# A change to a kernel

A Trainium2 kernel in Tile for eight cores. Each change is traced through the code before it is run; then its result is given, and at the end why.

## The inputs

From the reference program:

~~~python
kernel_name = 'mk_seq_preln_d1_jaxref_r4_8b9ab8'
~~~

The reference program's inputs, by name, type and shape, before any split over the cores:

~~~text
L0_attn_x: bfloat16 [2, 1024, 512]
L0_attn_Wq: bfloat16 [512, 64]
L0_attn_Wk: bfloat16 [512, 64]
L0_attn_Wv: bfloat16 [512, 128]
L0_attn_Wo: bfloat16 [128, 512]
L0_attn_Wb: bfloat16 [512, 64]
L0_attn_bb: bfloat16 [64]
L0_attn_Wd: bfloat16 [512, 64]
L0_attn_bd: bfloat16 [64]
L0_ffn_w1: bfloat16 [1408, 512]
L0_ffn_w2: bfloat16 [1408, 512]
L0_ffn_w3: bfloat16 [512, 1408]
~~~

## The kernel

This version passes the check below.

~~~python
import numpy as np
import ml_dtypes
from concourse import mybir
import concourse.bass as bass
from concourse.libnrt import PhysicalAddress, get_dma_mask_from_physical, logical_to_physical_core_id
A = mybir.AluOpType
F = mybir.ActivationFunctionType
ET = mybir.EngineType
BF = mybir.dt.bfloat16
F32 = mybir.dt.float32
F16 = mybir.dt.float16
I16 = mybir.dt.int16
U16 = mybir.dt.uint16
ALL8 = ("core_a", "core_b", "hbm")
EPS_LN = 1e-5
EPS_Q = 1e-8
NW = 1408 * 512
LEV = [64, 32, 16, 8, 4]
NLEV = len(LEV)
NCOL = 9
def input_shard_spec():
    return {
        "L0_attn_x": ("core_a", ("core_b", "hbm"), None),
        "L0_ffn_w1": (ALL8, None),
        "L0_ffn_w2": (ALL8, None),
        "L0_ffn_w3": (ALL8, None),
    }
def _tables():
    C = 128
    r = np.arange(C)[:, None]
    t = np.arange(C)[None, :]
    M = np.zeros((C, NCOL + 1, C), np.float32)
    M[:, 0] = -1.0 * (r <= t)
    for i, b in enumerate(LEV):
        mid = t // (2 * b) * 2 * b + b
        M[:, 1 + i] = -1.0 * np.where(t < mid, (r > t) & (r < mid), (r >= mid) & (r <= t))
    for j in range(3):
        M[:, 6 + j] = -1.0 * ((r <= t) & (r > 4 * (t // 4) + j))
    M[:, 9] = -1.0 * (r > t)
    mask = np.zeros((C, 3, C), np.float32)
    s = np.arange(C)[:, None]
    mask[:, 0] = (s // 4 == t // 4) & (s <= t)
    for i, b in ((1, 4), (2, 8)):
        mask[:, i] = (s // (2 * b) == t // (2 * b)) & (s % (2 * b) < b) & (t % (2 * b) >= b)
    return M.reshape(C, -1), mask.reshape(C, -1)
def kernel(tc, ins, outs):
    nc = tc.nc
    out = outs[0]
    G8 = [list(range(8))]
    x = ins["L0_attn_x"]
    M_np, mask_np = _tables()
    mt_d = nc.inline_tensor(M_np.astype(np.float16), name="mt")
    mk_d = nc.inline_tensor(mask_np.astype(np.float16), name="mk")
    id_d = nc.inline_tensor(np.eye(128, dtype=np.float32).astype(ml_dtypes.bfloat16), name="ident")
    cm_np = np.zeros((8, 128, 5), np.float32)
    for c in range(8):
        m = [1.0 if j < c % 4 else 0.0 for j in range(3)]
        cm_np[c, :] = [1 - m[1], 1 - m[2], m[0], m[1], m[2]]
    cm_d = nc.inline_tensor(cm_np, name="coremask")
    v, s, pe, gp, sy = nc.vector, nc.scalar, nc.tensor, nc.gpsimd, nc.sync
    with tc.sbuf_pool(name="sb", bufs=1) as sb, tc.psum_pool(name="ps", bufs=1) as ps:
        def T(shape, dt, name):
            return sb.tile(shape, dt, name=name)
        def P(tag, shape=None, dt=F32, name=None):
            return ps.tile(shape or [128, 512], dt, name=name or tag, tag=tag)
        MP = [(0, 2), (2, 6), (6, 8), (8, 11)]
        KP = [(0, 6), (6, 9), (9, 11)]
        gall = T([128, 8, 4], F32, "gall")
        sall = T([128, 8, 130], BF, "sall")
        w12all = [T([128, 8, (b - a) * 128], BF, f"w12all{i}") for i, (a, b) in enumerate(MP)]
        w3all = [T([128, 8, (b - a) * 64], BF, f"w3all{i}") for i, (a, b) in enumerate(KP)]
        land = [T([128, 8, 512], BF, "land0"), T([128, 8, 256], BF, "land1"), T([128, 8, 256], BF, "land2")]
        shared = [gall, sall] + w12all + w3all + land
        with tc.collective(replica_groups=G8, shared_outs=[t[:] for t in shared], sems=15) as cc, \
                tc.manual_schedule(engines={ET.PE, ET.Activation, ET.DVE, ET.SP, ET.Pool}):
            sem = iter(cc.sems)
            def bcast(dst, src):
                h = next(sem)
                inc = cc.remote_dma_broadcast_einops(dst[:], src, remote_sem=h, repeat="R p f -> S p R f")
                cc.wait_inc(h, inc, acquire=[dst[:]])
            s.preload_act_table_set("natural_log_exp_and_others")
            x_sb = T([128, 2, 512], BF, "x_sb")
            W3 = T([128, 3, 4, 64], BF, "W3")
            Wv = T([128, 4, 128], BF, "Wv")
            Wq = T([128, 4, 64], BF, "Wq")
            stage = T([128, 4, 64], BF, "stage_wb")
            v4 = lambda nm: ins[nm][:, :].rearrange("(p a) k -> p a k", a=4)
            w12 = [T([88, 2, 512], BF, f"w{i}s") for i in (1, 2)]
            w3s = T([128, 1408], BF, "w3s")
            Mt = T([128, 1280], F16, "Mt")
            mk = T([128, 384], F16, "mk")
            wo = T([128, 512], BF, "wo")
            cm = T([128, 5], F32, "cm")
            ident = T([128, 128], BF, "ident_sb")
            brow = T([128, 128], BF, "brow")
            bst = T([1, 64], BF, "bst")
            bdc = T([128, 1], BF, "bdc")
            top = T([128, 128], BF, "top")
            sy.dma_start(out=x_sb[:, 0, :], in_=x[0, 0:128, :])
            sy.dma_start(out=stage[:], in_=v4("L0_attn_Wb"))
            sy.dma_start(out=x_sb[:, 1, :], in_=x[0, 128:256, :])
            sy.dma_start(out=W3[:, 1], in_=v4("L0_attn_Wd"))
            sy.dma_start(out=W3[:, 2], in_=v4("L0_attn_Wk"))
            for i, nm in enumerate(("L0_ffn_w1", "L0_ffn_w2")):
                sy.dma_start(out=w12[i][:], in_=ins[nm][:, :].rearrange("(j p) d -> p j d", j=2))
            sy.dma_start(out=Wv[:], in_=v4("L0_attn_Wv"))
            sy.dma_start(out=w3s[0:64], in_=ins["L0_ffn_w3"][:, :])
            sy.dma_start(out=Mt[:], in_=mt_d[:, :])
            sy.dma_start(out=Wq[:], in_=v4("L0_attn_Wq"))
            sy.dma_start(out=wo[:], in_=ins["L0_attn_Wo"][:, :])
            pid_sp = sy.partition_id()
            sy.dma_start(out=cm[:], in_=cm_d[bass.ds(pid_sp, 1), :, :].rearrange("o p f -> (o p) f"))
            gp.dma_start(out=ident[:], in_=id_d[:, :])
            gp.dma_start(out=bst[:], in_=ins["L0_attn_bb"][:].rearrange("(o k) -> o k", o=1))
            gp.memset(brow[:], 0.0)
            gp.dma_start(out=brow[0:1, 64:128], in_=ins["L0_attn_bd"][:].rearrange("(o k) -> o k", o=1))
            gp.memset(top[:], 0.0)
            gp.memset(top[0:1, :], 1.0)
            ones = T([128, 128], BF, "ones")
            gp.memset(ones[:], 1.0)
            onesf = T([128, 128], F32, "onesf")
            gp.memset(onesf[:], 1.0)
            neg = T([128, 128], F16, "neg")
            gp.memset(neg[:], -1.0)
            gp.tensor_scalar(out=brow[0:1, 0:64], in0=bst[:], scalar1=-1.0, scalar2=None, op0=A.mult)
            for c in range(2):
                gp.dma_start(out=bdc[c * 64:(c + 1) * 64, :], in_=ins["L0_attn_bd"][:].rearrange("(k o) -> k o", o=1))
            kz = T([128, 516], BF, "kz")
            gp.memset(kz[:], 0.0)
            tl = T([128, 2], F32, "tl")
            gp.memset(tl[:], 1.0)
            gp.dma_start(out=mk[:], in_=mk_d[:, :])
            gp.dma_start(out=w3s[64:128, 0:1402], in_=ins["L0_ffn_w3"][:, 6:1408])
            bdf = T([128, 1], F32, "bdf")
            gp.tensor_copy(bdf[:], bdc[:])
            wom = T([128, 1], F32, "wom")
            woj = T([128, 512], F32, "woj")
            src, o, n = wo, 0, 256
            while n >= 32:
                gp.tensor_tensor(out=woj[:, o:o + n], in0=src[:, 0:n], in1=src[:, n:2 * n], op=A.add)
                src, o, n = woj[:, o:o + n], o + n, n // 2
            dmy = T([128, 128], BF, "dmy")
            v.memset(dmy[:], 0.0)
            epst = T([128, 1], F32, "epst")
            v.memset(epst[:], EPS_LN)
            gpart = T([128, 4], F32, "gpart")
            v.memset(gpart[:], 0.0)
            s_send = T([128, 130], BF, "s_send")
            v.memset(s_send[:, 128:130], 0.0)
            pid_v = v.partition_id()
            base_v = (pid_v // 4) * 4
            s.activation(W3[:, 0], stage[:], F.Copy, scale=-1.0)
            def fill(dst, n):
                for _ in range(n):
                    pe.matmul(dst[:, 0:128], lhsT=dmy[:], rhs=dmy[:], start=True, stop=True)
            fill(P("b4", name="DM"), 37)
            def stats(src, tag):
                st = T([128, 6], F32, "st" + tag)
                v.bn_stats(st[:], src)
                mv = T([128, 2], F32, "mv" + tag)
                return lambda: (v.bn_aggr(mv[:], st[:]), mv)[1]
            def rstd(mv, tag):
                lv = T([128, 1], F32, "lv" + tag)
                s.activation(lv[:], mv[:, 1:2], F.Ln, bias=epst[:])
                rs = T([128, 1], F32, "rs" + tag)
                s.activation(rs[:], lv[:], F.Exp, scale=-0.5)
                return rs
            xT = T([128, 4, 256], BF, "xT")
            hx = T([128, 2, 512], BF, "hx")
            tpx = [P("b3", [128, 4, 128], BF, "tpx0"), P("b7", [128, 4, 128], BF, "tpx1")]
            TM = [P(f"b{c}", name=f"TM{c}") for c in range(2)]
            KM = P("b4", name="KM")
            V = P("b2", name="V")
            def xpose(c):
                for a in range(4):
                    pe.transpose(tpx[c][:, a, :], hx[:, c, :].rearrange("p (d a) -> p a d", a=4)[:, a, :], ident[:])
            def proj(c):
                cs = slice(c * 128, (c + 1) * 128)
                for a in range(4):
                    pe.matmul(TM[c][:, 0:192], lhsT=xT[:, a, cs], rhs=W3[:, :, a, :], start=(a == 0), stop=False)
                pe.matmul(TM[c][:, 0:128], lhsT=top[:], rhs=brow[:], start=False, stop=True)
            def projv(c):
                cs = slice(c * 128, (c + 1) * 128)
                for a in range(4):
                    pe.matmul(V[:, c * 128:(c + 1) * 128], lhsT=xT[:, a, cs], rhs=Wv[:, a, :], start=(a == 0), stop=(a == 3))
            def projk(c, g, w):
                cs = slice(c * 128, (c + 1) * 128)
                o = (QP if g == 0 else V if g == 1 else KM)[c * 64:(c + 1) * 64, g * 128:(g + 1) * 128]
                for a in range(4):
                    pe.matmul(o, lhsT=w[:, a, :], rhs=xT[:, a, cs], start=(a == 0), stop=(a == 3))
            def apply(dst, src, mv, rs):
                v.tensor_scalar(out=dst, in0=src, scalar1=mv[:, 0:1], scalar2=rs[:], op0=A.subtract, op1=A.mult)
            ab = T([88, 2, 1024], BF, "ab")
            ab3 = T([64, 1408], BF, "ab3")
            def absw(dst, src):
                v.tensor_scalar(out=dst.bitcast(U16), in0=src.bitcast(U16), scalar1=0x7FFF, scalar2=None, op0=A.bitwise_and)
            raw12 = T([128, 1408], BF, "raw12")
            tpw = {}
            def wpose(i, mm=(0, 11)):
                if i < 2:
                    tp = tpw[i] = P(f"b{5 + i}", [128, 4, 176], BF, f"tpw{i}")
                    for k in range(4):
                        for j in range(2):
                            pe.transpose(tp[:, k, j * 88:(j + 1) * 88], w12[i][:, j, k * 128:(k + 1) * 128], ident[0:88, 0:88])
                else:
                    if 2 not in tpw:
                        tpw[2] = P("b6", [128, 11, 64], BF, "tpw3")
                    tp = tpw[2]
                    for m in range(*mm):
                        if m < 5:
                            pe.transpose(tp[:, m::6, :], w3s[:, m:1408:11], ident[:])
                        else:
                            pe.transpose(tp[:, 5, :], w3s[0:64, 5:1408:11], ident[0:64, 0:64])
            def wevac(i, p, f):
                a, b = MP[p]
                o = raw12[:, a * 128:b * 128].rearrange("p (q m w k) -> p w k q m", q=16, w=2, k=4)[:, i]
                f(o, tpw[i][:].rearrange("p k (q m) -> p k q m", m=11)[:, :, :, a:b])
            e = T([128, 2, 128], F32, "e")
            u = T([128, 2, 128], F32, "u")
            l = T([128, 2, 128], F32, "l")
            L = T([128, 2, 64], F16, "L")
            Lf = L[:].rearrange("p c k -> p (c k)")
            dtm = T([128, 2, 64], F32, "dtm")
            dk = T([128, 2, 64], F32, "dk")
            vsb = T([128, 2, 128], BF, "vsb")
            ek = T([128, 128], F32, "ek")
            uk = T([128, 128], F32, "uk")
            lk = T([128, 128], F32, "lk")
            def sp_u(dst, src):
                v.tensor_scalar(out=dst, in0=src, scalar1=1e18, scalar2=1.0, op0=A.min, op1=A.add)
            def sp_L(c):
                v.scalar_tensor_tensor(out=L[:, c], in0=TM[c][:, 0:64], scalar=6.0e4, in1=l[:, c, 0:64], op0=A.min, op1=A.max)
            def sp_d(c):
                v.tensor_tensor(out=dtm[:, c], in0=TM[c][:, 64:128], in1=l[:, c, 64:128], op=A.max)
            f0 = stats(x_sb[:, 0], "a0")
            mv0 = f0()
            f1 = stats(x_sb[:, 1], "a1")
            rs0 = rstd(mv0, "a0")
            mv1 = f1()
            rs1 = rstd(mv1, "a1")
            xc = T([128, 2, 512], BF, "xc")
            def centre(c, mv):
                v.tensor_scalar(out=xc[:, c], in0=x_sb[:, c], scalar1=mv[:, 0:1], scalar2=None, op0=A.subtract)
            apply(hx[:, 0], x_sb[:, 0], mv0, rs0)
            centre(0, mv0)
            xpose(0)
            wpose(0)
            apply(hx[:, 1], x_sb[:, 1], mv1, rs1)
            xpose(1)
            wpose(1)
            absw(ab[:, 0], w12[0][:].rearrange("p j d -> p (j d)"))
            s.copy(xT[:, :, 0:128], tpx[0][:])
            absw(ab[:, 1], w12[1][:].rearrange("p j d -> p (j d)"))
            GP = P("b3", name="GP")
            def magsum(i):
                src, n, k1 = (ab[:, i], 88, 8) if i < 2 else (ab3, 64, 11)
                for k in range(k1):
                    pe.matmul(GP[:, i:i + 1], lhsT=src[:, k * 128:(k + 1) * 128], rhs=ones[0:n, 0:1], start=(k == 0), stop=(k == k1 - 1))
            v.tensor_copy(xT[:, :, 128:256], tpx[1][:])
            proj(0)
            proj(1)
            for p in range(4):
                wevac(0, p, s.copy)
            wevac(1, 0, s.copy)
            absw(ab3[:], w3s[0:64])
            centre(1, mv1)
            s.activation(e[:, 0], TM[0][:, 0:128], F.Exp)
            s.activation(e[:, 1], TM[1][:, 0:128], F.Exp)
            projv(0)
            projv(1)
            sp_u(u[:, 0], e[:, 0])
            s.activation(l[:, 0], u[:, 0], F.Ln)
            sp_u(u[:, 1], e[:, 1])
            s.activation(l[:, 1], u[:, 1], F.Ln)
            for c in range(2):
                projk(c, 2, W3[:, 1])
            sp_L(0)
            sp_L(1)
            s.copy(vsb[:], V[:, 0:256].rearrange("p (c d) -> p c d", c=2))
            s.activation(ek[:], KM[:, 256:384], F.Exp, bias=bdf[:])
            wevac(1, 1, s.copy)
            magsum(0)
            magsum(1)
            sp_d(0)
            sp_d(1)
            for c in range(2):
                v.tensor_tensor(out=dk[:, c], in0=TM[c][:, 128:192], in1=dtm[:, c], op=A.mult)
            YT = {}
            def centred_x(c, h):
                b = (("b2", "b6") if c else ("b4", "b1"))[h]
                YT.setdefault(c, {})[h] = P(b, [128, 2, 128], F32, f"YT{c}{b}")
                for a in (2 * h, 2 * h + 1):
                    pe.matmul(YT[c][a // 2][:, a % 2], lhsT=xc[:, c, a * 128:(a + 1) * 128], rhs=ident[:], start=(a % 2 == 0), stop=False)
            sfx = Mt[:, 1152:1280]
            SU = P("b7", name="SU")
            pe.matmul(SU[:, 64:128], lhsT=sfx, rhs=L[:, 1, :], start=True, stop=True)
            pe.matmul(SU[:, 128:192], lhsT=sfx, rhs=L[:, 0, :], start=True, stop=True)
            pe.matmul(SU[:, 0:64], lhsT=sfx, rhs=L[:, 0, :], start=True, stop=False)
            pe.matmul(SU[:, 0:64], lhsT=neg[:], rhs=L[:, 1, :], start=False, stop=True)
            for h in range(2):
                hs = slice(h * 64, h * 64 + 64)
                pe.matmul(SU[hs, 192:193], lhsT=L[:, 0, :], rhs=neg[:, 0:1], start=True, stop=False)
                pe.matmul(SU[hs, 192:193], lhsT=L[:, 1, :], rhs=neg[:, 0:1], start=False, stop=True)
            pe.matmul(SU[64:128, 193:194], lhsT=L[:, 0, :], rhs=neg[:, 0:1], start=True, stop=True)
            DA = P("b5", name="DA")
            pe.matmul(DA[:], lhsT=Lf, rhs=Mt[:, 512:1024], start=True, stop=True)
            magsum(2)
            es = T([128, 192], F32, "es")
            s.activation(es[:], SU[:, 0:192], F.Exp)
            s.activation(s_send[:, 128:129], SU[:, 192:193], F.Exp)
            s.activation(tl[64:128, 0:1], SU[64:128, 193:194], F.Exp)
            sp_u(uk[:], ek[:])
            wevac(1, 2, v.tensor_copy)
            ks = T([128, 192], BF, "ks")
            v.tensor_tensor(out=ks[:, 0:128], in0=es[:, 0:128], in1=dk[:].rearrange("p c k -> p (c k)"), op=A.mult)
            v.tensor_tensor(out=ks[:, 128:192], in0=es[:, 128:192], in1=dk[:, 0], op=A.mult)
            s.activation(lk[:], uk[:], F.Ln)
            E = T([128, NCOL, 128], BF, "E")
            Ef = E[:].rearrange("p n t -> p (n t)")
            s.activation(Ef[:, 512:1024], DA[:], F.Exp)
            v.tensor_copy(gpart[:, 0:3], GP[:, 0:3])
            bcast(gall, gpart[:])
            dkm = T([128, 128], F32, "dkm")
            dkb = T([128, 128], BF, "dkb")
            v.scalar_tensor_tensor(out=dkm[:], in0=KM[:, 256:384], scalar=bdf[:], in1=lk[:], op0=A.add, op1=A.max)
            for c in range(2):
                projk(c, 1, W3[:, 2])
            ST = P("b1", name="ST")
            for h in range(2):
                hs = slice(h * 64, h * 64 + 64)
                for c in range(2):
                    pe.matmul(ST[hs, 0:128], lhsT=ks[:, c * 64:(c + 1) * 64], rhs=vsb[:, c, :], start=(c == 0), stop=(c == 1))
            pe.matmul(ST[64:128, 128:256], lhsT=ks[:, 128:192], rhs=vsb[:, 0, :], start=True, stop=True)
            QP = P("b3", name="QP")
            for c in range(2):
                projk(c, 0, Wq)
            qb = T([128, 128], BF, "qb")
            S0 = T([128, 128], BF, "S0")
            v.tensor_copy(s_send[:, 0:128], ST[:, 0:128])
            wevac(1, 3, s.copy)
            s.activation(woj[:, 480:512], woj[:, 448:480], F.Copy, scale=-1.0 / 512, accum_out=wom[:])
            s.copy(qb[:], QP[:, 0:128])
            GD = P("b7", name="GD")
            pe.matmul(GD[:, 128:256], lhsT=Lf, rhs=Mt[:, 1024:1152], start=True, stop=True)
            DB = P("b0", name="DB")
            pe.matmul(DB[:], lhsT=Lf, rhs=Mt[:, 0:512], start=True, stop=True)
            s.activation(Ef[:, 1024:1152], GD[:, 128:256], F.Exp)
            s.copy(S0[64:128], ST[64:128, 128:256])
            s.activation(Ef[:, 0:512], DB[:], F.Exp)
            v.tensor_tensor(out=dkb[:], in0=V[:, 128:256], in1=dkm[:], op=A.mult)
            v.tensor_copy(kz[:].rearrange("p (j s) -> p j s", s=129)[:, :, 0:128:4], dkb[:].rearrange("p (t j) -> p j t", j=4))
            centred_x(0, 0)
            centred_x(1, 0)
            GA = P("b3", name="GA")[:, 0:32]
            woc = T([128, 512], BF, "woc")
            s.activation(woc[:], wo[:], F.Identity, bias=wom[:])
            pe.matmul(GA, lhsT=onesf[:], rhs=gall[:].rearrange("p r f -> p (r f)"), start=True, stop=True)
            centred_x(0, 1)
            bcast(sall, s_send[:])
            gam = T([128, 4], F32, "gam")
            inv = T([128, 4], F32, "inv")
            raw3 = T([128, 704], BF, "raw3")
            SC, OT = {}, {}
            for c in range(2):
                SC[c] = P("b3" if c else "b5", name=f"SC{c}")
            SD = [P("b0" if c else "b7", name=f"SD{c}") for c in range(2)]
            Q = T([128, NCOL, 128], BF, "Q")
            K = T([128, NLEV, 128], BF, "K")
            def qmul(a, b):
                v.tensor_tensor(out=Q[:, a:b], in0=E[:, a:b], in1=qb[:].unsqueeze(1).to_broadcast([128, b - a, 128]), op=A.mult)
            def kmul(a, b):
                v.tensor_tensor(out=K[:, a:b], in0=E[:, 1 + a:1 + b], in1=dkb[:].unsqueeze(1).to_broadcast([128, b - a, 128]), op=A.mult)
            cp = T([128, 3], F32, "cp")
            gp.tensor_scalar(out=cp[:], in0=cm[:, 2:5], scalar1=tl[:, 0:1], scalar2=None, op0=A.mult)
            gp.tensor_tensor(out=Q[:, 8], in0=E[:, 8], in1=qb[:], op=A.mult)
            gp.tensor_tensor(out=Q[:, 0], in0=E[:, 0], in1=qb[:], op=A.mult)
            qmul(4, 8)
            kmul(3, 5)
            v.tensor_reduce(out=gam[:], in_=GA.rearrange("p (r f) -> p f r", r=8), axis=mybir.AxisListType.X, op=A.add)
            qmul(1, 4)
            v.tensor_scalar(out=inv[:], in0=gam[:], scalar1=1.0 / NW, scalar2=EPS_Q, op0=A.mult, op1=A.add)
            kmul(0, 3)
            tt = T([128, 2], F32, "tt")
            cw = T([128, 2], F32, "cw")
            Qw = T([128, 3, 128], BF, "Qw")
            v.tensor_tensor(out=tt[:], in0=sall[:, bass.ds(base_v + 1, 2), 128], in1=cm[:, 0:2], op=A.max)
            v.reciprocal(inv[:], inv[:])
            v.tensor_scalar(out=cw[:], in0=cp[:, 0:2], scalar1=tt[:, 1:2], scalar2=None, op0=A.mult)
            q12 = T([128, 176, 2, 4], I16, "q12")
            q3 = T([128, 704], I16, "q3")
            s12 = T([128, 1408], BF, "s12")
            s3 = T([128, 704], BF, "s3")
            r12 = raw12[:].rearrange("p (i w k) -> p i w k", w=2, k=4)
            q12f = q12[:].rearrange("p i w k -> p (i w k)")
            am = T([128, 2, 512], BF, "am")
            def score_a():
                for j in range(4):
                    for c in range(2):
                        rows = slice(c * 64, (c + 1) * 64)
                        rhs = qb[rows, :] if j == 3 else Q[rows, 6 + j, :]
                        pe.matmul(SC[c][:, 0:128], lhsT=kz[rows, j * 128:(j + 1) * 128], rhs=rhs, start=(j == 0), stop=(j == 3))
                for i, li in ((1, 4), (2, 3)):
                    for c in range(2):
                        rows = slice(c * 64, (c + 1) * 64)
                        pe.matmul(SC[c][:, i * 128:(i + 1) * 128], lhsT=K[rows, li, :], rhs=Q[rows, 1 + li, :], start=True, stop=True)
            def score_b():
                for li in range(3):
                    b = LEV[li]
                    for p0 in range(0, 128, 2 * b):
                        for c in range(2):
                            rows = slice(c * 64, (c + 1) * 64)
                            pe.matmul(SD[c][p0:p0 + b, p0 + b:p0 + 2 * b], lhsT=K[rows, li, p0:p0 + b], rhs=Q[rows, 1 + li, p0 + b:p0 + 2 * b], start=True, stop=True)
            def attend(c):
                for i in range(4):
                    pe.matmul(OT[c][:, 0:128], lhsT=vsb[:, c, :], rhs=am[:, c, i * 128:(i + 1) * 128], start=(c == 0 and i == 0), stop=(c == 1 and i == 3))
            def incoming():
                pe.matmul(OT[1][:, 0:128], lhsT=S0[64:128], rhs=Q[64:128, 0, :], start=True, stop=False)
                for j in (2, 1, 0):
                    for c in range(2):
                        rows = slice(c * 64, (c + 1) * 64)
                        pe.matmul(OT[c][:, 0:128], lhsT=Sl[rows, j, :], rhs=Qw[rows, j], start=False, stop=(c == 0 and j == 0))
            oT = T([128, 256], BF, "oT")
            yT = T([128, 2, 4, 128], BF, "yT")
            sq = T([128, 2, 4, 128], BF, "sq")
            rb = T([128, 2, 128], F32, "rb")
            rl = T([128, 2, 128], F32, "rl")
            x2T = T([128, 2, 4, 128], BF, "x2T")
            SS = {}
            def centred_o(c):
                for a in range(4):
                    pe.matmul(YT[c][a // 2][:, a % 2], lhsT=woc[:, a * 128:(a + 1) * 128], rhs=oT[:, c * 128:(c + 1) * 128], start=False, stop=(a % 2 == 1))
            def sq_out(c, h):
                s.activation(sq[:, c, 2 * h:2 * h + 2], YT[c][h][:], F.Square)
                v.tensor_copy(yT[:, c, 2 - 2 * h:4 - 2 * h], YT[c][1 - h][:])
            def sumsq(c, aa=(0, 4)):
                if c not in SS:
                    SS[c] = P("b3", [128, 128], F32, f"SS{c}")
                for a in range(*aa):
                    pe.matmul(SS[c][:], lhsT=ones[:], rhs=sq[:, c, a], start=(a == 0), stop=(a == 3))
            def rstd_y(c):
                s.activation(rl[:, c], SS[c][:], F.Ln, scale=1.0 / 512, bias=epst[:])
                s.activation(rb[:, c], rl[:, c], F.Exp, scale=-0.5)
            def scale_y(c):
                v.tensor_tensor(out=x2T[:, c], in0=yT[:, c], in1=rb[:, c].unsqueeze(1).to_broadcast([128, 4, 128]), op=A.mult)
            def quant_v(p):
                a, b = MP[p][0] * 16, MP[p][1] * 16
                for w in range(2):
                    v.tensor_scalar(out=q12[:, a:b, w, :], in0=r12[:, a:b, w, :], scalar1=inv[:, w:w + 1], scalar2=1.0, op0=A.mult, op1=A.min)
                quant_b(p)
            def quant_a(p):
                a, b = MP[p][0] * 16, MP[p][1] * 16
                gp.tensor_scalar(out=q12[:, a:b, 0, :], in0=r12[:, a:b, 0, :], scalar1=inv[:, 0:1], scalar2=None, op0=A.mult)
                s.activation(q12[:, a:b, 1, :], r12[:, a:b, 1, :], F.Copy, scale=inv[:, 1:2])
            def quant_b(p):
                a, b = MP[p][0] * 128, MP[p][1] * 128
                v.tensor_scalar(out=s12[:, a:b], in0=q12f[:, a:b], scalar1=1.0, scalar2=-1.0, op0=A.min, op1=A.max)
                bcast(w12all[p], s12[:, a:b])
            s.activation(Qw[:, 2], Q[:, 0], F.Copy, scale=cp[:, 2:3])
            quant_a(0)
            gp.tensor_scalar(out=Qw[:, 0], in0=Q[:, 0], scalar1=cw[:, 0:1], scalar2=tt[:, 0:1], op0=A.mult, op1=A.mult)
            s.activation(Qw[:, 1], Q[:, 0], F.Copy, scale=cw[:, 1:2])
            score_a()
            wpose(2, (0, 2))
            for c in range(2):
                fill(SD[c], 1)
            score_b()
            wpose(2, (2, 6))
            Sl = T([128, 3, 128], BF, "Sl")
            v.tensor_tensor(out=am[:, 0, 0:384], in0=SC[0][:, 0:384], in1=mk[:], op=A.mult)
            for c in range(2):
                s.copy(am[:, c, 384:512], SD[c][:, 0:128])
            quant_b(0)
            s.copy(raw3[:], tpw[2][:].rearrange("p m h -> p (m h)"))
            v.tensor_copy(Sl[:], sall[:, bass.ds(base_v, 3), 0:128])
            v.tensor_tensor(out=am[:, 1, 0:384], in0=SC[1][:, 0:384], in1=mk[:], op=A.mult)
            OT[0] = P("b5", name="OT0")
            OT[1] = P("b0", name="OT1")
            attend(0)
            incoming()
            s.copy(oT[:, 0:128], OT[0][:, 0:128])
            quant_v(1)
            attend(1)
            centred_o(0)
            centred_x(1, 1)
            s.copy(oT[:, 128:256], OT[1][:, 0:128])
            sq_out(0, 0)
            sq_out(0, 1)
            centred_o(1)
            sumsq(0, (0, 2))
            sq_out(1, 0)
            sq_out(1, 1)
            hid = T([128, 2, 11, 128], BF, "hid")
            GR = [(0, 2), (2, 4), (4, 6), (6, 8), (8, 10), (10, 11)]
            XB = [4, 1, 5, 6, 2]
            xn = [0]
            def up(c, g, raw=False, mid=None):
                m0, m1 = GR[g]
                n = m1 - m0
                X = P(f"b{XB[xn[0] % 5]}", [128, 2, 2, 128], F32, f"X{c}_{g}")
                xn[0] += 1
                for w in range(2):
                    for m in range(m0, m1):
                        pi = [i for i, (a, b) in enumerate(MP) if a <= m < b][0]
                        st8 = (MP[pi][1] - MP[pi][0]) * 8
                        wv = w12all[pi][:].rearrange("p r f -> p (r f)").rearrange("p (c s) -> p s c", s=st8)
                        if mid and (w, m) == (0, m0 + 1):
                            mid()
                        for k in range(4):
                            pe.matmul(X[:, w, m - m0, :], lhsT=wv[:, (m - MP[pi][0]) * 8 + w * 4 + k, :], rhs=(yT if raw else x2T)[:, c, k, :], start=(k == 0), stop=(k == 3))
                return X
            def gate(c, g, X, raw=False):
                m0, m1 = GR[g]
                n = m1 - m0
                sg = sb.tile([128, 2, 128], F32, name="sg", tag="sg", bufs=3)
                s.activation(sg[:, 0:n], X[:, 0, 0:n], F.Sigmoid)
                (gp if raw else v).tensor_tensor(out=hid[:, c, m0:m1, :], in0=X[:, 1, 0:n], in1=sg[:, 0:n], op=A.mult)
            def scaled(c, X):
                Xs = sb.tile([128, 2, 2, 128], F32, name="Xs", tag="Xs", bufs=4)
                v.tensor_tensor(out=Xs[:], in0=X[:], in1=rb[:, c].unsqueeze(1).unsqueeze(1).to_broadcast([128, 2, 2, 128]), op=A.mult)
                return Xs
            def zinit(c, d0, d1, b):
                Z[c, d0] = P(b, name=f"Z{c}{d0}")
                pe.matmul(Z[c, d0][:, d0 * 64:d1 * 64], lhsT=oT[:, c * 128:(c + 1) * 128], rhs=wo[:, d0 * 64:d1 * 64], start=True, stop=False)
            def down(c, d0, d1, m0=0, m1=11):
                for m in range(m0, m1):
                    pi = [i for i, (a, b) in enumerate(KP) if a <= m < b][0]
                    wv = w3all[pi][:].rearrange("p r (m d) -> p m r d", d=64)
                    pe.matmul(Z[c, d0][:, d0 * 64:d1 * 64], lhsT=hid[:, c, m, :], rhs=wv[:, m - KP[pi][0], d0:d1], start=False, stop=(m == 10))
            def settle(c, d0, d1):
                v.tensor_tensor(out=zsb[:, c, d0:d1], in0=Z[c, d0 // 64][:, d0:d1], in1=x_sb[:, c, d0:d1], op=A.add)
            zsb = T([128, 2, 512], BF, "zsb")
            Z = {}
            X = up(0, 0, True, lambda: sumsq(0, (2, 4)))
            quant_v(2)
            rstd_y(0)
            scale_y(0)
            quant_v(3)
            zinit(1, 0, 2, "b0")
            zinit(1, 2, 4, "b7")
            sumsq(1)
            rstd_y(1)
            s.preload_act_table_set("sigmoid_and_others")
            Xs = [scaled(0, X)]
            X = up(1, 0, True)
            scale_y(1)
            Xs.append(scaled(1, X))
            v.tensor_scalar(out=q3[:], in0=raw3[:], scalar1=inv[:, 2:3], scalar2=1.0, op0=A.mult, op1=A.min)
            v.tensor_scalar(out=s3[:], in0=q3[:], scalar1=-1.0, scalar2=None, op0=A.max)
            for i in range(len(KP)):
                bcast(w3all[i], s3[:, KP[i][0] * 64:KP[i][1] * 64])
            gate(0, 0, Xs[0], True)
            gate(1, 0, Xs[1], True)
            zinit(0, 0, 8, "b3")
            for c, g in ((0, 1), (0, 2), (1, 1), (0, 3), (0, 4), (0, 5)):
                gate(c, g, up(c, g))
            down(0, 0, 8)
            settle(0, 0, 512)
            for g in range(2, 6):
                gate(1, g, up(1, g))
            pieces = [(0, 0, 512, 1), (1, 0, 256, 2), (1, 256, 512, 2)]
            down(1, 0, 2, 0, 8)
            down(1, 2, 4, 0, 4)
            down(1, 0, 2, 8, 11)
            settle(1, 0, 128)
            down(1, 2, 4, 4, 11)
            settle(1, 128, 256)
            for i, b in ((2, "b5"), (3, "b3")):
                zinit(1, 2 * i, 2 * i + 2, b)
                down(1, 2 * i, 2 * i + 2)
                settle(1, 128 * i, 128 * i + 128)
            psem = list(sem)[:6]
            ov = out[:, :, :].rearrange("b t d -> (b t) d").rearrange("(r c p) d -> c p r d", c=2, p=128)
            for arm in tc.SwitchCoreId([ET.Pool, ET.SP], n=128):
                r = arm.logical % 8
                phys = [logical_to_physical_core_id(arm.logical - r + q, arm.node_id_4, trn_type="TRN2") for q in range(8)]
                masks = [get_dma_mask_from_physical(p, phys[0]) for p in phys]
                pa = PhysicalAddress.from_phys(phys[0], node_id=arm.node_id_4)
                for i, (c, d0, d1, n) in enumerate(pieces):
                    w = (d1 - d0) // n
                    for p in range(0, d1 - d0 if r else 0, w):
                        cc.remote_dma(land[i][:, r, p:p + w], zsb[:, c, d0 + p:d0 + p + w], remote_sem=psem[2 * i + (r >= 4)], pid=pa.pnc, routing_id=pa.rid, dma_engine_mask=masks[r])
                    if not r:
                        sy.dma_start(out=ov[c][:, 0, d0:d1], in_=zsb[:, c, d0:d1])
                        for h, (a, b) in enumerate(((1, 4), (4, 8))):
                            cc.wait_inc(psem[2 * i + h], n * sum(bin(masks[q]).count("1") for q in range(a, b)), acquire=[land[i][:, a:b]])
                            sy.dma_start(out=ov[c][:, a:b, d0:d1], in_=land[i][:, a:b])
~~~

## The check

Each version is built for the chip and then run in the instruction-level simulator with its race detector on. The run must end, and the outputs must be finite and agree with the reference within bounds. A version can fail by a data race, a semaphore race, a deadlock, NaN or inf, wrong values, a read of memory that it has not written, or a refusal by the build. The simulator fills memory that was never written with NaN and refuses most reads of bytes that still belong to an earlier tile. Tile gives a tile its slot at its first write; tiles of one tag take their slots in the order in which the code first writes them, while other ready work may be reordered; a deadlock over slots is found when the kernel is built.

## Change 1, to the kernel above

~~~diff
--- before.py
+++ after.py
@@ -288,7 +288,7 @@
             YT = {}
             def centred_x(c, h):
                 b = (("b2", "b6") if c else ("b4", "b1"))[h]
-                YT.setdefault(c, {})[h] = P(b, [128, 2, 128], F32, f"YT{c}{b}")
+                YT.setdefault(c, {})[h] = P(b, [128, 4, 128], F32, f"YT{c}{b}")
                 for a in (2 * h, 2 * h + 1):
                     pe.matmul(YT[c][a // 2][:, a % 2], lhsT=xc[:, c, a * 128:(a + 1) * 128], rhs=ident[:], start=(a % 2 == 0), stop=False)
             sfx = Mt[:, 1152:1280]
@@ -379,12 +379,12 @@
             v.tensor_reduce(out=gam[:], in_=GA.rearrange("p (r f) -> p f r", r=8), axis=mybir.AxisListType.X, op=A.add)
             qmul(1, 4)
             v.tensor_scalar(out=inv[:], in0=gam[:], scalar1=1.0 / NW, scalar2=EPS_Q, op0=A.mult, op1=A.add)
+            tt = T([128, 2], F32, "tt")
+            v.tensor_tensor(out=tt[:], in0=sall[:, bass.ds(base_v + 1, 2), 128], in1=cm[:, 0:2], op=A.max)
+            v.reciprocal(inv[:], inv[:])
             kmul(0, 3)
-            tt = T([128, 2], F32, "tt")
             cw = T([128, 2], F32, "cw")
             Qw = T([128, 3, 128], BF, "Qw")
-            v.tensor_tensor(out=tt[:], in0=sall[:, bass.ds(base_v + 1, 2), 128], in1=cm[:, 0:2], op=A.max)
-            v.reciprocal(inv[:], inv[:])
             v.tensor_scalar(out=cw[:], in0=cp[:, 0:2], scalar1=tt[:, 1:2], scalar2=None, op0=A.mult)
             q12 = T([128, 176, 2, 4], I16, "q12")
             q3 = T([128, 704], I16, "q3")
@@ -430,15 +430,15 @@
                 for a in range(4):
                     pe.matmul(YT[c][a // 2][:, a % 2], lhsT=woc[:, a * 128:(a + 1) * 128], rhs=oT[:, c * 128:(c + 1) * 128], start=False, stop=(a % 2 == 1))
             def sq_out(c, h):
-                s.activation(sq[:, c, 2 * h:2 * h + 2], YT[c][h][:], F.Square)
-                v.tensor_copy(yT[:, c, 2 - 2 * h:4 - 2 * h], YT[c][1 - h][:])
+                s.activation(sq[:, c, 2 * h:2 * h + 2], YT[c][h][:, 0:2], F.Square)
+                v.tensor_copy(yT[:, c, 2 - 2 * h:4 - 2 * h], YT[c][1 - h][:, 0:2])
             def sumsq(c, aa=(0, 4)):
                 if c not in SS:
-                    SS[c] = P("b3", [128, 128], F32, f"SS{c}")
+                    SS[c] = YT[c][0][:, 2]
                 for a in range(*aa):
-                    pe.matmul(SS[c][:], lhsT=ones[:], rhs=sq[:, c, a], start=(a == 0), stop=(a == 3))
+                    pe.matmul(SS[c], lhsT=ones[:], rhs=sq[:, c, a], start=(a == 0), stop=(a == 3))
             def rstd_y(c):
-                s.activation(rl[:, c], SS[c][:], F.Ln, scale=1.0 / 512, bias=epst[:])
+                s.activation(rl[:, c], SS[c], F.Ln, scale=1.0 / 512, bias=epst[:])
                 s.activation(rb[:, c], rl[:, c], F.Exp, scale=-0.5)
             def scale_y(c):
                 v.tensor_tensor(out=x2T[:, c], in0=yT[:, c], in1=rb[:, c].unsqueeze(1).to_broadcast([128, 4, 128]), op=A.mult)
@@ -455,8 +455,8 @@
                 a, b = MP[p][0] * 128, MP[p][1] * 128
                 v.tensor_scalar(out=s12[:, a:b], in0=q12f[:, a:b], scalar1=1.0, scalar2=-1.0, op0=A.min, op1=A.max)
                 bcast(w12all[p], s12[:, a:b])
+            quant_a(0)
             s.activation(Qw[:, 2], Q[:, 0], F.Copy, scale=cp[:, 2:3])
-            quant_a(0)
             gp.tensor_scalar(out=Qw[:, 0], in0=Q[:, 0], scalar1=cw[:, 0:1], scalar2=tt[:, 0:1], op0=A.mult, op1=A.mult)
             s.activation(Qw[:, 1], Q[:, 0], F.Copy, scale=cw[:, 1:2])
             score_a()
@@ -486,14 +486,20 @@
             sq_out(0, 0)
             sq_out(0, 1)
             centred_o(1)
-            sumsq(0, (0, 2))
+            Z = {}
+            def zinit(c, d0, d1, b):
+                Z[c, d0] = P(b, name=f"Z{c}{d0}")
+                pe.matmul(Z[c, d0][:, d0 * 64:d1 * 64], lhsT=oT[:, c * 128:(c + 1) * 128], rhs=wo[:, d0 * 64:d1 * 64], start=True, stop=False)
+            zinit(1, 0, 2, "b0")
+            zinit(1, 2, 4, "b7")
+            zinit(0, 0, 8, "b3")
             sq_out(1, 0)
             sq_out(1, 1)
             hid = T([128, 2, 11, 128], BF, "hid")
             GR = [(0, 2), (2, 4), (4, 6), (6, 8), (8, 10), (10, 11)]
-            XB = [4, 1, 5, 6, 2]
+            XB = [5, 1, 4, 6, 2]
             xn = [0]
-            def up(c, g, raw=False, mid=None):
+            def up(c, g, raw=False, mid=None, kord=(0, 1, 2, 3)):
                 m0, m1 = GR[g]
                 n = m1 - m0
                 X = P(f"b{XB[xn[0] % 5]}", [128, 2, 2, 128], F32, f"X{c}_{g}")
@@ -505,8 +511,8 @@
                         wv = w12all[pi][:].rearrange("p r f -> p (r f)").rearrange("p (c s) -> p s c", s=st8)
                         if mid and (w, m) == (0, m0 + 1):
                             mid()
-                        for k in range(4):
-                            pe.matmul(X[:, w, m - m0, :], lhsT=wv[:, (m - MP[pi][0]) * 8 + w * 4 + k, :], rhs=(yT if raw else x2T)[:, c, k, :], start=(k == 0), stop=(k == 3))
+                        for i, k in enumerate(kord):
+                            pe.matmul(X[:, w, m - m0, :], lhsT=wv[:, (m - MP[pi][0]) * 8 + w * 4 + k, :], rhs=(yT if raw else x2T)[:, c, k, :], start=(i == 0), stop=(i == 3))
                 return X
             def gate(c, g, X, raw=False):
                 m0, m1 = GR[g]
@@ -518,9 +524,6 @@
                 Xs = sb.tile([128, 2, 2, 128], F32, name="Xs", tag="Xs", bufs=4)
                 v.tensor_tensor(out=Xs[:], in0=X[:], in1=rb[:, c].unsqueeze(1).unsqueeze(1).to_broadcast([128, 2, 2, 128]), op=A.mult)
                 return Xs
-            def zinit(c, d0, d1, b):
-                Z[c, d0] = P(b, name=f"Z{c}{d0}")
-                pe.matmul(Z[c, d0][:, d0 * 64:d1 * 64], lhsT=oT[:, c * 128:(c + 1) * 128], rhs=wo[:, d0 * 64:d1 * 64], start=True, stop=False)
             def down(c, d0, d1, m0=0, m1=11):
                 for m in range(m0, m1):
                     pi = [i for i, (a, b) in enumerate(KP) if a <= m < b][0]
@@ -529,14 +532,11 @@
             def settle(c, d0, d1):
                 v.tensor_tensor(out=zsb[:, c, d0:d1], in0=Z[c, d0 // 64][:, d0:d1], in1=x_sb[:, c, d0:d1], op=A.add)
             zsb = T([128, 2, 512], BF, "zsb")
-            Z = {}
-            X = up(0, 0, True, lambda: sumsq(0, (2, 4)))
+            X = up(0, 0, True, lambda: sumsq(0), (2, 3, 0, 1))
             quant_v(2)
             rstd_y(0)
             scale_y(0)
             quant_v(3)
-            zinit(1, 0, 2, "b0")
-            zinit(1, 2, 4, "b7")
             sumsq(1)
             rstd_y(1)
             s.preload_act_table_set("sigmoid_and_others")
@@ -550,7 +550,6 @@
                 bcast(w3all[i], s3[:, KP[i][0] * 64:KP[i][1] * 64])
             gate(0, 0, Xs[0], True)
             gate(1, 0, Xs[1], True)
-            zinit(0, 0, 8, "b3")
             for c, g in ((0, 1), (0, 2), (1, 1), (0, 3), (0, 4), (0, 5)):
                 gate(c, g, up(c, g))
             down(0, 0, 8)
@@ -564,7 +563,7 @@
             settle(1, 0, 128)
             down(1, 2, 4, 4, 11)
             settle(1, 128, 256)
-            for i, b in ((2, "b5"), (3, "b3")):
+            for i, b in ((2, "b4"), (3, "b3")):
                 zinit(1, 2 * i, 2 * i + 2, b)
                 down(1, 2 * i, 2 * i + 2)
                 settle(1, 128 * i, 128 * i + 128)
~~~

### Trace

1. The hunks in diff order.
 - `centred_x`: YT tiles grow from [128,2,128] to [128,4,128] F32, tags b4, b1, b2, b6.
 - `tt` and `v.reciprocal(inv...)` move ahead of `kmul(0, 3)` on VectorE.
 - `sq_out` reads `[:, 0:2]`; SS becomes `YT[c][0][:, 2]`, leaving tag b3.
 - `quant_a(0)` moves ahead of the Qw[:, 2] activation.
 - `sumsq(0, (0, 2))` is removed; `Z`, `zinit` and the three zinit calls (b0, b7, b3) move up.
 - XB becomes [5, 1, 4, 6, 2]; `up` gains `kord`.
 - The first `up` takes `sumsq(0)` whole as `mid` and order (2, 3, 0, 1).
 - Two old zinit places go; the final zinit tag changes from b5 to b4.

2. YT size. 4*128*4 = 2048 bytes, exactly one bank. Columns 0:256 hold a%2 = 0 and 1, 256:384 hold SS, 384:512 stay unwritten. Is anything unwritten read? Square and copy now take `[:, 0:2]`, shape [128,2,128], matching `sq[:, c, 2h:2h+2]` and `yT[:, c, 2-2h:4-2h]`. `rstd_y` reads index 2 only, after the ones matmul writes it on all 128 partitions. The unwritten quarter has no reader.

3. Accumulation bits. The Trainium skill (PSUM page) says a first_mm clears bits over the whole 2 KiB bank, data kept. Can SS's `start=(a == 0)` spoil YT? For c=0, `centred_o(0)` and for c=1 `centred_o(1)` are both issued on TensorE before the first sumsq, and matmuls complete in program order per the TensorE page. No YT matmul without start follows, so the cleared bits are never consulted by YT. SS itself: a=0 start overwrites columns 256:384, a=1..3 add. `centred_x` keeps its scheme: a=2h starts and clears the bank, a=2h+1 finds bits clear and overwrites index 1. Sums come out unchanged.

4. Bank collisions in the shared bank. For c=0 the bank is b4. Its readers are ACT's Square in `sq_out(0,0)` and VectorE's copy in `sq_out(0,1)`, the latter writing yT[:, 0, 0:2]. `mid` fires at (w, m) = (0, 1), after m=0 has consumed k = 2, 3, 0, 1; k = 0 and 1 need that very copy, and the sumsq needs all of sq[:, 0]. Both readers are finished.
 For c=1 the bank is b2. `sumsq(1)` needs sq[:, 1] from ACT, but the VectorE copy of YT[1][0] in `sq_out(1,1)` feeds yT[:, 1, 0:2], which sumsq does not read. Does anything order that copy before the matmul write? SS[1] is a view of the same tile, and Tile serializes any two engines on the same bank within one tensor, so the earlier-coded copy is waited for. No unordered pair remains there; `rstd_y` reads after the stop matmul by plain data dependency.

5. Slots, one buffer per tag. Calls to `up` in order with tags: X0_0 b5, X1_0 b1, X0_1 b4, X0_2 b6, X1_1 b2, X0_3 b5, X0_4 b1, X0_5 b4, X1_2 b6, X1_3 b2, X1_4 b5, X1_5 b1.
 - b5: OT0 was last read by `s.copy(oT[:, 0:128]...)`, coded earlier.
 - b1: YT[0][1] was last read in `sq_out(0,*)`.
 - b4: YT[0][0] now lives until `rstd_y(0)`; X0_1 is the third call, coded later. Under the old XB, X0_0 would have asked for b4 while SS0 was unwritten; the reorder removes that.
 - b6: YT[1][1] is done in `sq_out(1,*)`.
 - b2: YT[1][0] lives until `rstd_y(1)`, before X1_1.
 - The final zinit on b4 follows X0_5, whose gate is issued in the first gate loop. On b3, Z(0,0) is read by `settle(0, 0, 512)` beforehand.

6. Moved zinits. b0: SD1, then OT1, read by `s.copy(oT[:, 128:256]...)` before. b7: SD0, read by the am copy. b3: SC1, read by the am[:, 1] multiply; SS no longer uses b3, so no tile stands between. Could TensorE block on these in a cycle? `centred_o(1)` already waits for oT of c=1, which follows attend(1), which needs all these am writes. Every release is already behind it. Operands oT and wo are written. The dictionary Z is created before the first call, and keys (1,0), (1,2), (0,0) match `down` and `settle`: settle(1,128,256) uses 128//64 = 2. Each zinit starts its own bank and the later downs accumulate there with nothing else writing b0, b7 or b3.

7. kord. For X0_0, i=0 takes k=2 with start, i=3 takes k=1 with stop; weight index and rhs both use k, so the product sum is the same. Later calls use the default. Does `i` shadow the piece index? `pi` comes from a list comprehension with its own scope and is computed before the loop. Other groups in the X bank are completed one after the other.

8. VectorE reorder. `tt` reads sall, so kmul(0,3) now waits for the remote state. Does any core's sall send need kmul? s_send is written from ST and SU, and `bcast(sall...)` is coded before; K[:, 0:3] feeds only score_b. The wait cannot close on itself. gam, then inv, then reciprocal keep their order; `cm` is loaded and `tt` is named before use. `cw` still follows `tt`.

9. quant_a earlier. GpSimd keeps cp, Q8, Q0, q12, Qw0. ACT writes q12[..., 1, :] before Qw[:, 2]; inv is issued earlier on VectorE, raw12 piece 0 is evacuated long before. The two outputs are distinct buffers. Harmless.

10. Activation timing. `rstd_y(0)` and `rstd_y(1)` use Ln and Exp before the sigmoid preload, as coded order shows. sumsq(0) waits inside up(0,0) for w12all[0]; its send by quant_b(0) depends on neither. quant_v(2) on VectorE precedes scale_y(0) and needs no TensorE result of that point.

11. Weighing. The riskiest new access is the SS[1] matmul into the bank that VectorE still copies YT[1][0] from; the same-tile bank dependency closes it, and the retagged X tiles ask for b4 and b2 only after rstd_y. No fault was found, so the expected result is a pass.

Verdict before the run: it passes the check (chance of passing: 88 in 100).

### Result

The version passed the check.

## Why change 1 passed

A near version deadlocked:

~~~text
concourse.bass_interp.DeadlockException: Deadlock detected!
Tile Z00_590 (needed by I-591, InstMatmult from kernel.py::492) is waiting for a slot of tag 'b3' of pool 'ps' (bufs=1); all of that tag's slots are held by SS0_587.
If the tiles on a line above must be live at the same time, raise bufs= for their tag or give some of them another tag.
Core 0, ins I-599, InstMatmult from kernel.py::516 deadlocked waiting for instruction I-591, InstMatmult from kernel.py::492 to start in instruction I-599
Core 0, ins I-600, InstMatmult from kernel.py::516 deadlocked waiting for instruction I-599, InstMatmult from kernel.py::516 to start in instruction I-600
[cut]
~~~

From that version to this one:

~~~diff
--- before.py
+++ after.py
@@ -289,5 +289,5 @@
             def centred_x(c, h):
                 b = (("b2", "b6") if c else ("b4", "b1"))[h]
-                YT.setdefault(c, {})[h] = P(b, [128, 2, 128], F32, f"YT{c}{b}")
+                YT.setdefault(c, {})[h] = P(b, [128, 4, 128], F32, f"YT{c}{b}")
                 for a in (2 * h, 2 * h + 1):
                     pe.matmul(YT[c][a // 2][:, a % 2], lhsT=xc[:, c, a * 128:(a + 1) * 128], rhs=ident[:], start=(a % 2 == 0), stop=False)
@@ -431,13 +431,13 @@
                     pe.matmul(YT[c][a // 2][:, a % 2], lhsT=woc[:, a * 128:(a + 1) * 128], rhs=oT[:, c * 128:(c + 1) * 128], start=False, stop=(a % 2 == 1))
             def sq_out(c, h):
-                s.activation(sq[:, c, 2 * h:2 * h + 2], YT[c][h][:], F.Square)
-                v.tensor_copy(yT[:, c, 2 - 2 * h:4 - 2 * h], YT[c][1 - h][:])
+                s.activation(sq[:, c, 2 * h:2 * h + 2], YT[c][h][:, 0:2], F.Square)
+                v.tensor_copy(yT[:, c, 2 - 2 * h:4 - 2 * h], YT[c][1 - h][:, 0:2])
             def sumsq(c, aa=(0, 4)):
                 if c not in SS:
-                    SS[c] = P("b3", [128, 128], F32, f"SS{c}")
+                    SS[c] = YT[c][0][:, 2]
                 for a in range(*aa):
-                    pe.matmul(SS[c][:], lhsT=ones[:], rhs=sq[:, c, a], start=(a == 0), stop=(a == 3))
+                    pe.matmul(SS[c], lhsT=ones[:], rhs=sq[:, c, a], start=(a == 0), stop=(a == 3))
             def rstd_y(c):
-                s.activation(rl[:, c], SS[c][:], F.Ln, scale=1.0 / 512, bias=epst[:])
+                s.activation(rl[:, c], SS[c], F.Ln, scale=1.0 / 512, bias=epst[:])
                 s.activation(rb[:, c], rl[:, c], F.Exp, scale=-0.5)
             def scale_y(c):
@@ -493,5 +493,4 @@
             zinit(1, 0, 2, "b0")
             zinit(1, 2, 4, "b7")
-            sumsq(0, (0, 2))
             zinit(0, 0, 8, "b3")
             sq_out(1, 0)
@@ -534,5 +533,5 @@
                 v.tensor_tensor(out=zsb[:, c, d0:d1], in0=Z[c, d0 // 64][:, d0:d1], in1=x_sb[:, c, d0:d1], op=A.add)
             zsb = T([128, 2, 512], BF, "zsb")
-            X = up(0, 0, True, lambda: sumsq(0, (2, 4)), (2, 3, 0, 1))
+            X = up(0, 0, True, lambda: sumsq(0), (2, 3, 0, 1))
             quant_v(2)
             rstd_y(0)
~~~

Most fragile is the slot of tag `b3`, `bufs=1`, now that `zinit(0, 0, 8, "b3")` is coded before the first `up`.

In the near version `sumsq(0, (0, 2))` wrote SS0 first, in `P("b3", [128, 128], F32, f"SS{c}")`. The next TensorE line, `zinit(0, 0, 8, "b3")`, asked for the same slot. SS0 is freed only after its reader `rstd_y(0)`, which needs `sumsq(0, (2, 4))`, the `mid` of the later `up(0, 0, ...)`. On the in-order TensorE queue that half stood behind the blocked zinit. The message names this: Z00_590, needed by I-591, waits for `b3`, held by SS0_587, and I-599 and I-600 queue behind I-591.

Here `SS[c] = YT[c][0][:, 2]` needs no `b3` slot. The holder before Z00 is SC1, whose reader, the am[:, 1] multiply, needs nothing coded later. The 2048-byte YT tile fills one bank; its sums finish in `centred_o` before sumsq's start clears the bank's bits, and the clear keeps data (Trainium skill, PSUM page).

The deciding rule, from message and code: with one slot per tag, no tile may wait for a holder whose last reader needs work queued behind the waiter.

On a chip. No chip run of this version is shown, and a pass in the simulator leaves that open.

The trace in hindsight. The forecast was right. Step 6 decided it: "SS no longer uses b3, so no tile stands between". Steps 3 and 4 close the shared bank. Step 6 has one false phrase and one loose one. "attend(1), which needs all these am writes": attend(1) reads only am[:, 1]; SD0's copy goes to am[:, 0, 384:512], read by attend(0), earlier on the same queue, so the order holds. "nothing else writing b0, b7 or b3" holds while the three moved sums accumulate, but b3 is written again: the last `zinit` writes Z for (1, 6) in b3, after `settle(0, 0, 512)`, as step 5 says. Step 11's "the retagged X tiles ask for b4 and b2" is wrong about b2: the last entry of XB is 2 before and after, so X1_1 kept its tag. The recounted bank size and the twelve X tags stand. The pass settles, for the simulator, the copy of YT[1][0] against sumsq(1) and the earlier `tt`.

To carry over. When a PSUM tile's first write moves ahead on TensorE, find who holds its one-slot tag and check that the holder's last reader needs no matmul coded after that write. When a sum moves into a spare part of a bank, check that the bank's other accumulations have ended before its start.
